# A change to a kernel

A Trainium2 kernel in Tile for eight cores. Each change is traced through the code before it is run; then its result is given, and at the end why.

## The inputs

From the reference program:

~~~python
kernel_name = 'mk_flamingo_gated_d2_seqx_r4_c39691'
~~~

The reference program's inputs, by name, type and shape, before any split over the cores:

~~~text
x: bfloat16 [2, 512, 1024]
ctx_4096: bfloat16 [2, 1024, 1024]
g_xattn: bfloat16 [2]
g_ffn: bfloat16 [2]
L0_xattn_x1_scale: bfloat16 [1]
L0_xattn_x1_zp: bfloat16 [1]
L0_xattn_x2_scale: bfloat16 [1]
L0_xattn_x2_zp: bfloat16 [1]
L0_ffn_W_org: bfloat16 [1024, 1024]
L0_ffn_lora_down: bfloat16 [8, 1024, 64]
L0_ffn_lora_up: bfloat16 [8, 64, 1024]
L0_ffn_lora_keys: bfloat16 [8, 128]
L0_ffn_Wq: bfloat16 [128, 1024]
L1_xattn_Wq: bfloat16 [1024, 1024]
L1_xattn_Wk: bfloat16 [1024, 256]
L1_xattn_Wv: bfloat16 [1024, 256]
L1_xattn_Wo: bfloat16 [1024, 1024]
L1_ffn_gate_w: bfloat16 [1025, 3]
L1_ffn_gate_b: bfloat16 [3]
L1_ffn_w1: bfloat16 [3, 1024, 1024]
L1_ffn_b1: bfloat16 [3, 1024]
L1_ffn_w2: bfloat16 [3, 1024, 1024]
L1_ffn_b2: bfloat16 [3, 1024]
~~~

## The kernel

This version passes the check below.

~~~python
import math
import numpy as np
import concourse.bass as bass
import concourse.tile as tile
from concourse import mybir
F32 = mybir.dt.float32
BF = mybir.dt.bfloat16
U8 = mybir.dt.uint8
AF = mybir.ActivationFunctionType
ALU = mybir.AluOpType
AX = mybir.AxisListType
PSUM = bass.MemoryType.PSUM
GROUPS = [list(range(8))]
D = 1024
KT = 8
HD = 32
def input_shard_spec():
    return {
        "x": ("core_a", ("core_b", "hbm"), None),
        "ctx_4096": ("core_a", None, None),
        "L0_ffn_W_org": (("core_a", "core_b", "hbm"), None),
    }
def kernel(tc, ins, outs):
    nc = tc.nc
    out = outs[0]
    S, V, A, P, T = nc.sync, nc.vector, nc.scalar, nc.gpsimd, nc.tensor
    ident_np = np.eye(128, dtype=np.float32)
    vt = np.zeros((8, 128, 2), np.float32)
    bm = np.zeros((8, 128, 16), np.float32)
    for r in range(8):
        row = (r % 4) * 128 + np.arange(128)
        vl = int(512 * 0.3)
        vt[r, :, 0] = (row < vl) / (vl * 1024.0)
        vt[r, :, 1] = (row >= vl) / ((512 - vl) * 1024.0)
        for R in range(8):
            bm[r, :, R] = float(R // 4 == r // 4)
            bm[r, :, 8 + R] = float(R == 4 * (r // 4))
    ident_d = nc.inline_tensor(ident_np, name="ident_np")
    vt_d = nc.inline_tensor(vt.reshape(8 * 128, 2), name="vt_np")
    bm_d = nc.inline_tensor(bm.reshape(8 * 128, 16), name="bm_np")
    import contextlib
    with contextlib.ExitStack() as es:
        wp = es.enter_context(tc.tile_pool(name="wp", bufs=6))
        cp = es.enter_context(tc.tile_pool(name="cp", bufs=1))
        xp = es.enter_context(tc.tile_pool(name="xp", bufs=2))
        sp = es.enter_context(tc.tile_pool(name="sp", bufs=4))
        p2 = es.enter_context(tc.tile_pool(name="p2", bufs=3, space=PSUM))
        p1 = es.enter_context(tc.tile_pool(name="p1", bufs=2, space=PSUM))
        pid = nc.sync.partition_id()
        pidg = nc.gpsimd.partition_id()
        x_bf = cp.tile([128, D], BF, name="x_bf")
        S.dma_start(out=x_bf[:], in_=ins["x"][0])
        craw = wp.tile([128, KT, D], BF, name="craw", tag="w")
        cv = ins["ctx_4096"][0].rearrange("(k p) n -> p k n", p=128)
        sc_bf = cp.tile([128, 8], BF, name="sc_bf")
        for i, (nm, w) in enumerate(
            (("g_xattn", 2), ("g_ffn", 2), ("L0_xattn_x1_scale", 1), ("L0_xattn_x1_zp", 1),
             ("L0_xattn_x2_scale", 1), ("L0_xattn_x2_zp", 1))
        ):
            c0 = i * 2 if i < 2 else i + 2
            A.dma_start(out=sc_bf[:, c0:c0 + w], in_=ins[nm][None, :].to_broadcast([128, w]))
        for k in range(0, KT, 2):
            S.dma_start(out=craw[:, k:k + 2, :], in_=cv[:, k:k + 2, :])
        wo_raw = cp.tile([128, D], BF, name="wo_raw")
        S.dma_start(out=wo_raw[:], in_=ins["L0_ffn_W_org"][:, :])
        ident = cp.tile([128, 128], BF, name="ident")
        P.dma_start(out=ident[:], in_=ident_d[:, :])
        vtm = cp.tile([128, 2], F32, name="vtm")
        P.dma_start(out=vtm[:], in_=vt_d[bass.ds(pidg * 128, 128), :])
        bmm = cp.tile([128, 16], F32, name="bmm")
        P.dma_start(out=bmm[:], in_=bm_d[bass.ds(pidg * 128, 128), :])
        cown = cp.tile([128, 2, D], BF, name="cown")
        S.dma_start(
            out=cown[:],
            in_=ins["ctx_4096"][0, bass.ds((pid % 4) * 256, 256), :].rearrange("(k p) n -> p k n", p=128),
        )
        wkv = cp.tile([128, 2, KT, 256], BF, name="wkv")
        S.dma_start(out=wkv[:, 0], in_=ins["L1_xattn_Wk"].rearrange("(k p) n -> p k n", p=128))
        S.dma_start(out=wkv[:, 1], in_=ins["L1_xattn_Wv"].rearrange("(k p) n -> p k n", p=128))
        lwq = cp.tile([128, D], BF, name="lwq")
        S.dma_start(out=lwq[:], in_=ins["L0_ffn_Wq"][:, :])
        lkeys = cp.tile([8, 128], BF, name="lkeys")
        A.dma_start(out=lkeys[:], in_=ins["L0_ffn_lora_keys"][:, :])
        lora = wp.tile([128, 2, KT, 512], BF, name="lora", tag="w")
        ldv = ins["L0_ffn_lora_down"].rearrange("e (k p) r -> p k e r", p=128)
        for k in range(KT):
            S.dma_start(
                out=lora[:, 0, k, :].rearrange("p (e r) -> p e r", e=8), in_=ldv[:, k]
            )
        lup = lora[:, 1].rearrange("p k n -> p (k n)").rearrange("p (j n) -> p j n", j=4)
        S.dma_start(
            out=lup, in_=ins["L0_ffn_lora_up"].rearrange("e r n -> (e r) n").rearrange("(j p) n -> p j n", p=128)
        )
        gw_bf = cp.tile([128, KT, 3], BF, name="gw_bf")
        A.dma_start(out=gw_bf[:], in_=ins["L1_ffn_gate_w"][0:D, :].rearrange("(k p) n -> p k n", p=128))
        gwl = cp.tile([128, 6], BF, name="gwl")
        A.dma_start(out=gwl[:, 0:3], in_=ins["L1_ffn_gate_w"][D:D + 1, :].to_broadcast([128, 3]))
        A.dma_start(out=gwl[:, 3:6], in_=ins["L1_ffn_gate_b"][None, :].to_broadcast([128, 3]))
        b1T = cp.tile([128, 3, KT], BF, name="b1T")
        for e in range(3):
            A.dma_start(out=b1T[:, e, :], in_=ins["L1_ffn_b1"][e].rearrange("(k p) -> p k", p=128))
        b2 = cp.tile([1, 3, D], BF, name="b2")
        A.dma_start(out=b2[:], in_=ins["L1_ffn_b2"][None, :, :])
        def load_w(name, ap):
            t = wp.tile([128, KT, D], BF, name=name, tag="w")
            S.dma_start(out=t[:], in_=ap)
            return t
        sc = cp.tile([128, 8], F32, name="sc")
        V.tensor_copy(sc[:], sc_bf[:])
        rs = cp.tile([128, 2], F32, name="rs")
        V.reciprocal(rs[:, 0:1], sc[:, 4:5])
        V.reciprocal(rs[:, 1:2], sc[:, 6:7])
        tg = cp.tile([128, 4], F32, name="tg")
        A.activation(tg[:], sc[:, 0:4], AF.Tanh)
        c1 = cp.tile([128, 1], F32, name="c1")
        V.tensor_scalar(c1[:], tg[:, 0:1], sc[:, 4:5], sc[:, 6:7], ALU.mult, ALU.mult)
        nhalf = cp.tile([128, 1], F32, name="nhalf")
        V.memset(nhalf[:], -0.5)
        ones_bf = cp.tile([128, 128], BF, name="ones_bf")
        V.memset(ones_bf[:], 1.0)
        ones_f = cp.tile([1, 128], F32, name="ones_f")
        V.memset(ones_f[:], 1.0)
        def stats(xt):
            st = sp.tile([128, 2, 6], F32, name="st")
            for i in range(2):
                V.bn_stats(st[:, i, :], xt[:, i * 512:(i + 1) * 512])
            mv = sp.tile([128, 2], F32, name="mv")
            V.bn_aggr(mv[:], st[:])
            ve = sp.tile([128, 1], F32, name="ve")
            V.tensor_scalar(ve[:], mv[:, 1:2], 1e-5, None, ALU.add)
            rstd = sp.tile([128, 1], F32, name="rstd")
            P.tensor_tensor(rstd[:], ve[:], nhalf[:], ALU.pow)
            nmr = sp.tile([128, 1], F32, name="nmr")
            V.tensor_scalar(nmr[:], mv[:, 0:1], rstd[:], -1.0, ALU.mult, ALU.mult)
            return mv, rstd, nmr
        def transpose_to(dst, src_bf, sub=None):
            pt = p1.tile([128, KT, 128], BF, name="pt", tag="b1")
            for k in range(KT):
                T.transpose(pt[:, k, :], src_bf[:, k * 128:(k + 1) * 128], ident[:])
            if sub is None:
                V.tensor_copy(dst[:, 0:4, :], pt[:, 0:4, :])
                A.copy(dst[:, 4:8, :], pt[:, 4:8, :])
            else:
                V.tensor_scalar(dst[:], pt[:], sub, None, ALU.subtract)
        def norm_T(xt, name):
            mv, rstd, nmr = stats(xt)
            h = xp.tile([128, D], BF, name="h")
            V.tensor_scalar(h[:], xt[:], rstd[:], nmr[:], ALU.mult, ALU.add)
            hT = xp.tile([128, KT, 128], BF, name="hT")
            transpose_to(hT, h)
            return hT, rstd, nmr
        _, rstd, nmr = stats(x_bf)
        qa = sp.tile([128, 2], F32, name="qa")
        V.tensor_scalar(qa[:, 0:1], rstd[:], rs[:, 0:1], None, ALU.mult)
        V.tensor_scalar(qa[:, 1:2], nmr[:], rs[:, 0:1], sc[:, 5:6], ALU.mult, ALU.add)
        q1u = cp.tile([128, D], U8, name="q1u")
        V.tensor_scalar(q1u[:], x_bf[:], qa[:, 0:1], qa[:, 1:2], ALU.mult, ALU.add)
        q1b = cp.tile([128, D], BF, name="q1b")
        V.tensor_scalar(q1b[:], q1u[:], sc[:, 5:6], None, ALU.subtract)
        q1T = xp.tile([128, KT, 128], BF, name="hT")
        transpose_to(q1T, q1b)
        q2 = wp.tile([128, KT, D], BF, name="q2", tag="w")
        q2u = cp.tile([128, KT, D], U8, name="q2u")
        for k in range(KT):
            eng = (A, P)[k % 2]
            if eng is A:
                A.activation(q2u[:, k, :], craw[:, k, :], AF.Identity, scale=rs[:, 1:2], bias=sc[:, 7:8])
            else:
                P.tensor_scalar(q2u[:, k, :], craw[:, k, :], rs[:, 1:2], sc[:, 7:8], ALU.mult, ALU.add)
            V.tensor_scalar(q2[:, k, :], q2u[:, k, :], sc[:, 7:8], None, ALU.subtract)
        def gemm(ps, hT, w, first=True, last=True, wsel=None):
            for n in range(2):
                for k in range(KT):
                    T.matmul(ps[:, n * 512:(n + 1) * 512], lhsT=hT[:, k, :], rhs=w(k, n),
                             start=first and k == 0, stop=last and k == KT - 1)
        ps_a = p2.tile([128, D], F32, name="ps_a", tag="b2")
        gemm(ps_a, q1T, lambda k, n: q2[:, k, n * 512:(n + 1) * 512])
        x1 = xp.tile([128, D], F32, name="xres")
        for n in range(2):
            s = slice(n * 512, (n + 1) * 512)
            V.scalar_tensor_tensor(x1[:, s], ps_a[:, s], c1[:], x_bf[:, s], ALU.mult, ALU.add)
        wT = cp.tile([128, KT, 128], BF, name="wT")
        transpose_to(wT, wo_raw)
        wTall = wp.tile([128, 8, KT * 128], BF, name="wTall", tag="w")
        with tc.collective(replica_groups=GROUPS, shared_outs=[wTall[:]], sems=1, stream="w") as cc:
            inc = cc.remote_dma_broadcast_einops(
                wTall[:], wT[:].rearrange("p k n -> p (k n)"), remote_sem=cc.sems[0], repeat="R p f -> S p R f")
            cc.wait_inc(cc.sems[0], inc, acquire=[wTall[:]])
        wTv = wTall[:].rearrange("p r (k o) -> p r k o", k=KT)
        cT = cp.tile([128, KT, 256], BF, name="cT")
        for t in range(2):
            pt = p1.tile([128, KT, 128], BF, name="pt", tag="b1")
            for k in range(KT):
                T.transpose(pt[:, k, :], cown[:, t, k * 128:(k + 1) * 128], ident[:])
            A.copy(cT[:, :, t * 128:(t + 1) * 128], pt[:])
        kvo = cp.tile([128, 1024], BF, name="kvo")
        ps_kv = p2.tile([128, 1024], F32, name="ps_kv", tag="b2")
        for g in range(2):
            for k in range(KT):
                T.matmul(ps_kv[:, g * 256:(g + 1) * 256], lhsT=wkv[:, 0, k, g * 128:(g + 1) * 128],
                         rhs=cT[:, k, :], start=k == 0, stop=k == KT - 1)
        for t in range(2):
            for k in range(KT):
                T.matmul(ps_kv[:, 512 + t * 256:512 + (t + 1) * 256], lhsT=cT[:, k, t * 128:(t + 1) * 128],
                         rhs=wkv[:, 1, k, :], start=k == 0, stop=k == KT - 1)
        A.copy(kvo[:], ps_kv[:])
        kvall = wp.tile([128, 8, 1024], BF, name="kvall", tag="w")
        with tc.collective(replica_groups=GROUPS, shared_outs=[kvall[:]], sems=1, stream="kv") as cc:
            inc = cc.remote_dma_broadcast_einops(
                kvall[:], kvo[:], remote_sem=cc.sems[0], repeat="R p f -> S p R f")
            cc.wait_inc(cc.sems[0], inc, acquire=[kvall[:]])
        kvs = cp.tile([128, 4, 1024], BF, name="kvs")
        S.dma_start(out=kvs[:], in_=kvall[:, bass.ds((pid // 4) * 4, 4), :])
        def KTap(g, row0, k0, kn):
            v = kvs[row0:row0 + 32, :, g * 256:(g + 1) * 256]
            r0 = k0 // 256
            if kn >= 256:
                return v[:, r0:r0 + kn // 256, :]
            return v[:, r0, k0 % 256:k0 % 256 + kn]
        def Vap(kt, kv):
            return kvs[:, kt // 2, 512 + (kt % 2) * 256 + kv * 32:512 + (kt % 2) * 256 + kv * 32 + 32]
        pk = p1.tile([128, 64], F32, name="pk", tag="b1")
        pkb = pk[:].bitcast(BF)
        T.transpose(pkb[:, 0:8], lkeys[:], ident[0:8, 0:8])
        kT = cp.tile([128, 8], BF, name="kT")
        V.tensor_copy(kT[:], pkb[:, 0:8])
        pg = p1.tile([128, KT, 8], F32, name="pg", tag="b1")
        for k in range(KT):
            T.matmul(pg[:, k, :], lhsT=lwq[:, k * 128:(k + 1) * 128], rhs=kT[:], start=True, stop=True)
        Gm = cp.tile([128, KT, 8], BF, name="Gm")
        V.tensor_scalar(Gm[:], pg[:], 1.0 / (512.0 * math.sqrt(128.0)), None, ALU.mult)
        h1T, _, _ = norm_T(x1, "h1")
        pr = p1.tile([8, 128], F32, name="pr", tag="b1")
        for k in range(KT):
            T.matmul(pr[:], lhsT=Gm[:, k, :], rhs=h1T[:, k, :], start=k == 0, stop=k == KT - 1)
        pl = cp.tile([8, 1], F32, name="pl")
        V.reduce_sum(pl[:], pr[:], axis=AX.X)
        plall = cp.tile([8, 8, 1], F32, name="plall")
        with tc.collective(replica_groups=GROUPS, shared_outs=[plall[:]], sems=1, stream="s") as cc:
            inc = cc.remote_dma_broadcast_einops(
                plall[:], pl[:], remote_sem=cc.sems[0], repeat="R p f -> S p R f")
            cc.wait_inc(cc.sems[0], inc, acquire=[plall[:]])
        ps_b = p2.tile([128, D], F32, name="ps_b", tag="b2")
        gemm(ps_b, h1T, lambda k, n: wTv[:, 4 * n:4 * n + 4, k, :], last=False)
        pd = p1.tile([128, 4, 128], F32, name="pd", tag="b1")
        for j in range(4):
            for k in range(KT):
                T.matmul(pd[:, j, :], lhsT=lora[:, 0, k, j * 128:(j + 1) * 128], rhs=h1T[:, k, :],
                         start=k == 0, stop=k == KT - 1)
        lg = sp.tile([8, 8], F32, name="lg")
        V.tensor_tensor(lg[:], plall[:, :, 0], bmm[0:8, 0:8], ALU.mult)
        ls = sp.tile([8, 1], F32, name="ls")
        V.reduce_sum(ls[:], lg[:], axis=AX.X)
        identf = cp.tile([8, 8], F32, name="identf")
        V.tensor_copy(identf[:], ident[0:8, 0:8])
        lsb = sp.tile([8, 128], F32, name="lsb")
        V.tensor_copy(lsb[:], ls[:].to_broadcast([8, 128]))
        pc = p1.tile([128, 8], F32, name="pc", tag="b1")
        T.matmul(pc[:], lhsT=lsb[:], rhs=identf[:], start=True, stop=True)
        nmx = sp.tile([128, 1], F32, name="nmx")
        V.tensor_reduce(nmx[:], pc[:], AX.X, ALU.max, negate=True)
        ce = sp.tile([128, 8], F32, name="ce")
        cs = sp.tile([128, 1], F32, name="cs")
        A.activation(ce[:], pc[:], AF.Exp, bias=nmx[:], accum_out=cs[:])
        cr = sp.tile([128, 1], F32, name="cr")
        V.reciprocal(cr[:], cs[:])
        cf = sp.tile([128, 4], F32, name="cf")
        for hh in range(2):
            q = slice(64 * hh, 64 * hh + 64)
            V.tensor_scalar(cf[q, :], ce[q, hh:8:2], cr[q, :], None, ALU.mult)
        hlT = cp.tile([128, 4, 128], BF, name="hlT")
        for j in range(4):
            V.tensor_scalar(hlT[:, j, :], pd[:, j, :], cf[:, j:j + 1], None, ALU.mult)
        for n in range(2):
            for j in range(4):
                T.matmul(ps_b[:, n * 512:(n + 1) * 512], lhsT=hlT[:, j, :], rhs=lup[:, j, n * 512:(n + 1) * 512],
                         start=False, stop=j == 3)
        x2 = xp.tile([128, D], F32, name="xres")
        for n in range(2):
            s = slice(n * 512, (n + 1) * 512)
            V.scalar_tensor_tensor(x2[:, s], ps_b[:, s], tg[:, 2:3], x1[:, s], ALU.mult, ALU.add)
        wq = load_w("wq", ins["L1_xattn_Wq"].rearrange("(k p) n -> p k n", p=128))
        wqp = wp.tile([128, KT, D], BF, name="wqp", tag="w")
        for k in range(KT):
            for g in range(2):
                P.tensor_copy(
                    wqp[:, k, g * 512:(g + 1) * 512].rearrange("p (j l d) -> p j l d", j=4, l=4),
                    wq[:, k, g * 512:(g + 1) * 512].rearrange("p (l j d) -> p j l d", j=4, l=4),
                )
        wo = wp.tile([128, KT, D], BF, name="wo", tag="w")
        wov = ins["L1_xattn_Wo"].rearrange("(g l j d) n -> g j l d n", g=2, l=4, j=4)
        for g in range(2):
            for l in range(4):
                S.dma_start(out=wo[32 * l:32 * l + 32, 4 * g:4 * g + 4, :],
                            in_=wov[g, :, l].rearrange("j d n -> d j n"))
        w1 = [load_w(f"w1_{e}", ins["L1_ffn_w1"][e].rearrange("(k p) n -> p k n", p=128)) for e in range(3)]
        w2 = [load_w(f"w2_{e}", ins["L1_ffn_w2"][e].rearrange("(k p) n -> p k n", p=128)) for e in range(3)]
        h2T, _, _ = norm_T(x2, "h2")
        QT = cp.tile([128, 2, 4, 128], BF, name="QT")
        for g in range(2):
            pq = p1.tile([128, 4, 128], F32, name="pq", tag="b1")
            for j in range(4):
                for k in range(KT):
                    T.matmul(pq[:, j, :], lhsT=wqp[:, k, g * 512 + j * 128:g * 512 + (j + 1) * 128], rhs=h2T[:, k, :], start=k == 0, stop=k == KT - 1)
            A.activation(QT[:, g], pq[:], AF.Copy, scale=HD ** -0.5)
        O = cp.tile([128, 2, 4, 4, HD], BF, name="O")
        ap_ = es.enter_context(tc.tile_pool(name="attn", bufs=2))
        for g in range(2):
            for j in range(4):
                for l in range(4):
                    r = slice(32 * l, 32 * l + 32)
                    psS = p2.tile([128, D], F32, name="psS", tag="b2")
                    for n in range(2):
                        T.matmul(psS[:, n * 512:(n + 1) * 512], lhsT=QT[r, g, j, :],
                                 rhs=KTap(g, 32 * l, n * 512, 512), start=True, stop=True)
                    nm = sp.tile([128, 1], F32, name="nm")
                    V.tensor_reduce(nm[:], psS[:], AX.X, ALU.max, negate=True)
                    Pm = ap_.tile([128, D], BF, name="Pm")
                    sm = sp.tile([128, 1], F32, name="sm")
                    A.activation(Pm[:], psS[:], AF.Exp, bias=nm[:], accum_out=sm[:])
                    rm = sp.tile([128, 1], F32, name="rm")
                    V.reciprocal(rm[:], sm[:])
                    PT = ap_.tile([128, KT, 128], BF, name="PT")
                    transpose_to(PT, Pm)
                    po = p1.tile([128, HD], F32, name="po", tag="b1")
                    for k in range(KT):
                        T.matmul(po[:], lhsT=PT[:, k, :], rhs=Vap(k, 4 * g + l), start=k == 0, stop=k == KT - 1)
                    V.tensor_scalar(O[:, g, j, l, :], po[:], rm[:], None, ALU.mult)
        OT = xp.tile([128, KT, 128], BF, name="hT")
        transpose_to(OT, O[:].rearrange("p g j l d -> p (g j l d)"))
        ps_o = p2.tile([128, D], F32, name="ps_o", tag="b2")
        gemm(ps_o, OT, lambda k, n: wo[:, k, n * 512:(n + 1) * 512])
        x3 = xp.tile([128, D], F32, name="xres")
        for n in range(2):
            s = slice(n * 512, (n + 1) * 512)
            V.scalar_tensor_tensor(x3[:, s], ps_o[:, s], tg[:, 1:2], x2[:, s], ALU.mult, ALU.add)
        h3T, rstd, nmr = norm_T(x3, "h3")
        junk = cp.tile([128, D], BF, name="junk")
        rsum = sp.tile([128, 1], F32, name="rsum")
        A.activation(junk[:], x3[:], AF.Abs, scale=rstd[:], bias=nmr[:], accum_out=rsum[:])
        pgl = p1.tile([128, 3], F32, name="pgl", tag="b1")
        for k in range(KT):
            T.matmul(pgl[:], lhsT=h3T[:, k, :], rhs=gw_bf[:, k, :], start=k == 0, stop=k == KT - 1)
        gwlf = cp.tile([128, 6], F32, name="gwlf")
        V.tensor_copy(gwlf[:], gwl[:])
        glg = sp.tile([128, 3], F32, name="glg")
        V.tensor_tensor(glg[:], pgl[:], gwlf[:, 3:6], ALU.add)
        pst = p1.tile([1, 2], F32, name="pst", tag="b1")
        T.matmul(pst[:], lhsT=rsum[:], rhs=vtm[:], start=True, stop=True)
        pay = cp.tile([8, 8], F32, name="pay")
        V.memset(pay[:], 0.0)
        V.tensor_copy(pay[0:1, 0:2], pst[:])
        V.tensor_copy(pay[0:1, 2:5], glg[0:1, :])
        gall = cp.tile([8, 8, 8], F32, name="gall")
        with tc.collective(replica_groups=GROUPS, shared_outs=[gall[:]], sems=1, stream="s") as cc:
            inc = cc.remote_dma_broadcast_einops(
                gall[:], pay[:], remote_sem=cc.sems[0], repeat="R p f -> S p R f")
            cc.wait_inc(cc.sems[0], inc, acquire=[gall[:]])
        acts = []
        for e, fn in ((0, AF.Tanh), (1, AF.Gelu), (2, AF.Silu)):
            pp_ = p2.tile([128, KT, 128], F32, name="pp_", tag="b2")
            b1f = sp.tile([128, KT], F32, name="b1f")
            V.tensor_copy(b1f[:], b1T[:, e, :])
            aT = cp.tile([128, KT, 128], BF, name=f"aT{e}")
            for f in range(KT):
                for k in range(KT):
                    T.matmul(pp_[:, f, :], lhsT=w1[e][:, k, f * 128:(f + 1) * 128], rhs=h3T[:, k, :],
                             start=k == 0, stop=k == KT - 1)
                A.activation(aT[:, f, :], pp_[:, f, :], fn, bias=b1f[:, f:f + 1])
            acts.append(aT)
        pgb = p1.tile([128, 64], F32, name="pgb", tag="b1")
        T.matmul(pgb[:], lhsT=ones_f[:], rhs=gall[0:1].rearrange("p r f -> p (r f)"), start=True, stop=True)
        gb = sp.tile([128, 8, 8], F32, name="gb")
        V.tensor_copy(gb[:], pgb[:].rearrange("p (r f) -> p r f", r=8))
        vts = sp.tile([128, 5], F32, name="vts")
        tmpg = sp.tile([128, 8], F32, name="tmpg")
        for f in range(5):
            m0 = 0 if f < 2 else 8
            V.tensor_tensor(tmpg[:], gb[:, :, f], bmm[:, m0:m0 + 8], ALU.mult)
            V.reduce_sum(vts[:, f:f + 1], tmpg[:], axis=AX.X)
        rat = sp.tile([128, 1], F32, name="rat")
        V.tensor_scalar(rat[:], vts[:, 0:1], 1e-8, None, ALU.add)
        V.reciprocal(rat[:], rat[:])
        V.tensor_tensor(rat[:], rat[:], vts[:, 1:2], ALU.mult)
        LG = sp.tile([128, 2, 3], F32, name="LG")
        V.scalar_tensor_tensor(LG[:, 0, :], gwlf[:, 0:3], rat[:], glg[:], ALU.mult, ALU.add)
        V.scalar_tensor_tensor(LG[:, 1, :], gwlf[:, 0:3], rat[:], vts[:, 2:5], ALU.mult, ALU.add)
        mx = sp.tile([128, 1], F32, name="mx")
        V.tensor_reduce(mx[:], LG[:, 0, :], AX.X, ALU.max)
        nmx2 = sp.tile([128, 1], F32, name="nmx2")
        V.tensor_scalar(nmx2[:], mx[:], -1.0, None, ALU.mult)
        gs = sp.tile([128, 3], F32, name="gs")
        gsum = sp.tile([128, 1], F32, name="gsum")
        A.activation(gs[:], LG[:, 0, :], AF.Exp, bias=nmx2[:], accum_out=gsum[:])
        gr = sp.tile([128, 1], F32, name="gr")
        V.reciprocal(gr[:], gsum[:])
        V.tensor_scalar(gs[:], gs[:], gr[:], None, ALU.mult)
        v1 = sp.tile([128, 1], F32, name="v1")
        V.tensor_reduce(v1[:], gs[:], AX.X, ALU.max)
        t1 = sp.tile([128, 4], F32, name="t1")
        V.tensor_tensor(t1[:, 0:1], gs[:, 0:1], gs[:, 1:2], ALU.min)
        V.tensor_tensor(t1[:, 1:2], gs[:, 0:1], gs[:, 1:2], ALU.max)
        V.tensor_tensor(t1[:, 2:3], t1[:, 1:2], gs[:, 2:3], ALU.min)
        V.tensor_tensor(t1[:, 3:4], t1[:, 0:1], t1[:, 2:3], ALU.max)
        den = sp.tile([128, 1], F32, name="den")
        V.scalar_tensor_tensor(den[:], v1[:], 1e-8, t1[:, 3:4], ALU.add, ALU.add)
        V.reciprocal(den[:], den[:])
        V.tensor_tensor(den[:], den[:], tg[:, 3:4], ALU.mult)
        wv = sp.tile([128, 2], F32, name="wv")
        V.tensor_tensor(wv[:, 0:1], v1[:], den[:], ALU.mult)
        V.tensor_tensor(wv[:, 1:2], t1[:, 3:4], den[:], ALU.mult)
        gt = sp.tile([128, 3], F32, name="gt")
        V.tensor_tensor(gt[:, 0:1], LG[:, 1, 0:1], LG[:, 1, 1:2], ALU.is_ge)
        V.tensor_tensor(gt[:, 1:2], LG[:, 1, 0:1], LG[:, 1, 2:3], ALU.is_ge)
        V.tensor_tensor(gt[:, 2:3], LG[:, 1, 1:2], LG[:, 1, 2:3], ALU.is_ge)
        rk = sp.tile([128, 3], F32, name="rk")
        V.scalar_tensor_tensor(rk[:, 0:1], gt[:, 0:1], -1.0, gt[:, 1:2], ALU.mult, ALU.subtract)
        V.tensor_scalar(rk[:, 0:1], rk[:, 0:1], 2.0, None, ALU.add)
        V.scalar_tensor_tensor(rk[:, 1:2], gt[:, 0:1], 1.0, gt[:, 2:3], ALU.add, ALU.subtract)
        V.tensor_tensor(rk[:, 2:3], gt[:, 1:2], gt[:, 2:3], ALU.add)
        cgt = sp.tile([128, 2, 3], F32, name="cgt")
        V.tensor_scalar(cgt[:, 0, :], rk[:], 0.0, wv[:, 0:1], ALU.is_equal, ALU.mult)
        V.tensor_scalar(cgt[:, 1, :], rk[:], 1.0, wv[:, 1:2], ALU.is_equal, ALU.mult)
        cg = sp.tile([128, 3], F32, name="cg")
        V.tensor_tensor(cg[:], cgt[:, 0, :], cgt[:, 1, :], ALU.add)
        acc = x3
        ofin = cp.tile([128, D], BF, name="ofin")
        for e in range(3):
            pe = p2.tile([128, D], F32, name="pe", tag="b2")
            for n in range(2):
                s = slice(n * 512, (n + 1) * 512)
                T.matmul(pe[:, s], lhsT=ones_bf[0:1, :], rhs=b2[:, e, s], start=True, stop=False)
                for k in range(KT):
                    T.matmul(pe[:, s], lhsT=acts[e][:, k, :], rhs=w2[e][:, k, s], start=False, stop=k == KT - 1)
            dst = ofin if e == 2 else xp.tile([128, D], F32, name="xres")
            for n in range(2):
                s = slice(n * 512, (n + 1) * 512)
                V.scalar_tensor_tensor(dst[:, s], pe[:, s], cg[:, e:e + 1], acc[:, s], ALU.mult, ALU.add)
            acc = dst
        oall = wp.tile([128, 8, D], BF, name="oall", tag="w")
        with tc.collective(replica_groups=GROUPS, shared_outs=[oall[:]], sems=1, stream="o") as cc:
            inc = cc.remote_dma_broadcast_einops(
                oall[:], ofin[:], remote_sem=cc.sems[0], repeat="R p f -> S p R f")
            cc.wait_inc(cc.sems[0], inc, acquire=[oall[:]])
        S.dma_start(out=out.rearrange("b (r p) n -> p (b r) n", p=128), in_=oall[:])
~~~

## The check

Each version is built for the chip and then run in the instruction-level simulator with its race detector on. The run must end, and the outputs must be finite and agree with the reference within bounds. A version can fail by a data race, a semaphore race, a deadlock, NaN or inf, wrong values, a read of memory that it has not written, or a refusal by the build. The simulator fills memory that was never written with NaN and refuses most reads of bytes that still belong to an earlier tile. Tile gives a tile its slot at its first write; tiles of one tag take their slots in the order in which the code first writes them, while other ready work may be reordered; a deadlock over slots is found when the kernel is built.

## Change 1, to the kernel above

~~~diff
--- before.py
+++ after.py
@@ -3,6 +3,9 @@
 import concourse.bass as bass
 import concourse.tile as tile
 from concourse import mybir
+from concourse.libnrt import PhysicalAddress
+from concourse.kernels.custom_comms import subchip_allgather
+from concourse.kernels.custom_comms.operand import DstId, remote_transfer
 F32 = mybir.dt.float32
 BF = mybir.dt.bfloat16
 U8 = mybir.dt.uint8
@@ -11,6 +14,7 @@
 AX = mybir.AxisListType
 PSUM = bass.MemoryType.PSUM
 GROUPS = [list(range(8))]
+N_ARMS = subchip_allgather.NODE * (1 if subchip_allgather.plan(4, 0) == subchip_allgather.plan(4, 1) else 4)
 D = 1024
 KT = 8
 HD = 32
@@ -120,6 +124,14 @@
         V.memset(ones_bf[:], 1.0)
         ones_f = cp.tile([1, 128], F32, name="ones_f")
         V.memset(ones_f[:], 1.0)
+        K2 = [cp.tile([128, D], BF, name=f"K2_{u}") for u in range(4)]
+        V2 = cp.tile([128, KT, 8, 64], BF, name="V2")
+        m4z = [cp.tile([128, 4, 128], BF, name=f"m4z{u}") for u in range(4)]
+        for u in range(4):
+            P.memset(K2[u][32:64, :], 1.0)
+            P.memset(K2[u][96:128, :], 1.0)
+            P.memset(m4z[u][:], 0.0)
+        P.memset(V2[:], 1.0)
         def stats(xt):
             st = sp.tile([128, 2, 6], F32, name="st")
             for i in range(2):
@@ -204,21 +216,28 @@
                 T.matmul(ps_kv[:, 512 + t * 256:512 + (t + 1) * 256], lhsT=cT[:, k, t * 128:(t + 1) * 128],
                          rhs=wkv[:, 1, k, :], start=k == 0, stop=k == KT - 1)
         A.copy(kvo[:], ps_kv[:])
-        kvall = wp.tile([128, 8, 1024], BF, name="kvall", tag="w")
-        with tc.collective(replica_groups=GROUPS, shared_outs=[kvall[:]], sems=1, stream="kv") as cc:
-            inc = cc.remote_dma_broadcast_einops(
-                kvall[:], kvo[:], remote_sem=cc.sems[0], repeat="R p f -> S p R f")
-            cc.wait_inc(cc.sems[0], inc, acquire=[kvall[:]])
         kvs = cp.tile([128, 4, 1024], BF, name="kvs")
-        S.dma_start(out=kvs[:], in_=kvall[:, bass.ds((pid // 4) * 4, 4), :])
-        def KTap(g, row0, k0, kn):
-            v = kvs[row0:row0 + 32, :, g * 256:(g + 1) * 256]
-            r0 = k0 // 256
-            if kn >= 256:
-                return v[:, r0:r0 + kn // 256, :]
-            return v[:, r0, k0 % 256:k0 % 256 + kn]
-        def Vap(kt, kv):
-            return kvs[:, kt // 2, 512 + (kt % 2) * 256 + kv * 32:512 + (kt % 2) * 256 + kv * 32 + 32]
+        with tc.collective(replica_groups=GROUPS, shared_outs=[kvs[:]], sems=2, stream="kv") as cc:
+            passed = cc.remote_sem_update_broadcast(cc.sems[1]).ins
+            for arm in tc.SwitchCoreId([mybir.EngineType.Pool], n=N_ARMS):
+                me = subchip_allgather.plan(4, arm.node_id_4 & 1)[arm.pa.phys]
+                cc.remote_dma_fused([
+                    remote_transfer(
+                        dst_ids=[DstId(rid=PhysicalAddress.from_phys(w.dst).rid, pnc=PhysicalAddress.from_phys(w.dst).pnc)],
+                        dma_engine_mask=w.engines, remote_sem=cc.sems[0].sem, src=kvo[:], dst=kvs[:, me.rank, :])
+                    for w in me.writes])
+            cc.wait_inc(cc.sems[0], 16, acquire=[kvs[:]])
+            cc.wait_inc(cc.sems[1], passed.remote_sem_inc(), acquire=[kvs[:]])
+        for r4 in range(4):
+            P.tensor_copy(
+                V2[:, 2 * r4:2 * r4 + 2].rearrange("p t v c -> p (t v) c")[:, :, 0:HD],
+                kvs[:, r4, 512:1024].rearrange("p (x d) -> p x d", d=HD))
+        for g in range(2):
+            for a in range(2):
+                for i in range(2):
+                    P.tensor_copy(
+                        K2[2 * g + a][64 * i:64 * i + HD, :].rearrange("p (r c) -> p r c", r=4),
+                        kvs[64 * i + 32 * a:64 * i + 32 * a + HD, :, g * 256:(g + 1) * 256])
         pk = p1.tile([128, 64], F32, name="pk", tag="b1")
         pkb = pk[:].bitcast(BF)
         T.transpose(pkb[:, 0:8], lkeys[:], ident[0:8, 0:8])
@@ -296,38 +315,63 @@
         w1 = [load_w(f"w1_{e}", ins["L1_ffn_w1"][e].rearrange("(k p) n -> p k n", p=128)) for e in range(3)]
         w2 = [load_w(f"w2_{e}", ins["L1_ffn_w2"][e].rearrange("(k p) n -> p k n", p=128)) for e in range(3)]
         h2T, _, _ = norm_T(x2, "h2")
-        QT = cp.tile([128, 2, 4, 128], BF, name="QT")
+        Q2 = [cp.tile([128, 4, 128], BF, name=f"Q2_{u}") for u in range(4)]
         for g in range(2):
             pq = p1.tile([128, 4, 128], F32, name="pq", tag="b1")
             for j in range(4):
                 for k in range(KT):
                     T.matmul(pq[:, j, :], lhsT=wqp[:, k, g * 512 + j * 128:g * 512 + (j + 1) * 128], rhs=h2T[:, k, :], start=k == 0, stop=k == KT - 1)
-            A.activation(QT[:, g], pq[:], AF.Copy, scale=HD ** -0.5)
-        O = cp.tile([128, 2, 4, 4, HD], BF, name="O")
-        ap_ = es.enter_context(tc.tile_pool(name="attn", bufs=2))
-        for g in range(2):
+            A.activation(Q2[2 * g][:], pq[:], AF.Copy, scale=HD ** -0.5)
+            for i in range(2):
+                V.tensor_scalar(Q2[2 * g + 1][64 * i:64 * i + 32], pq[64 * i + 32:64 * i + 64], HD ** -0.5, None, ALU.mult)
+        ap_ = es.enter_context(tc.tile_pool(name="attn", bufs=3))
+        OT = xp.tile([128, KT, 128], BF, name="hT")
+        nms = [cp.tile([128, 4, 2], F32, name=f"nm{u}") for u in range(4)]
+        def sub_max(u, j):
+            for i in range(2):
+                ps = p2.tile([128, D], F32, name="psM", tag="b2")
+                for n in range(2):
+                    T.matmul(ps[:, n * 512:(n + 1) * 512], lhsT=Q2[u][64 * i:64 * i + 32, j, :],
+                             rhs=K2[u][64 * i:64 * i + 32, n * 512:(n + 1) * 512], start=True, stop=True)
+                V.tensor_reduce(nms[u][:, j, i:i + 1], ps[:], AX.X, ALU.max, negate=True)
+        def put_max(u):
+            V.tensor_copy(m4z[u][:, :, 32:128:64], nms[u][:])
+            pt = p1.tile([128, 4, 128], F32, name="ptm", tag="b1")
             for j in range(4):
-                for l in range(4):
-                    r = slice(32 * l, 32 * l + 32)
-                    psS = p2.tile([128, D], F32, name="psS", tag="b2")
-                    for n in range(2):
-                        T.matmul(psS[:, n * 512:(n + 1) * 512], lhsT=QT[r, g, j, :],
-                                 rhs=KTap(g, 32 * l, n * 512, 512), start=True, stop=True)
-                    nm = sp.tile([128, 1], F32, name="nm")
-                    V.tensor_reduce(nm[:], psS[:], AX.X, ALU.max, negate=True)
-                    Pm = ap_.tile([128, D], BF, name="Pm")
-                    sm = sp.tile([128, 1], F32, name="sm")
-                    A.activation(Pm[:], psS[:], AF.Exp, bias=nm[:], accum_out=sm[:])
-                    rm = sp.tile([128, 1], F32, name="rm")
-                    V.reciprocal(rm[:], sm[:])
-                    PT = ap_.tile([128, KT, 128], BF, name="PT")
-                    transpose_to(PT, Pm)
-                    po = p1.tile([128, HD], F32, name="po", tag="b1")
-                    for k in range(KT):
-                        T.matmul(po[:], lhsT=PT[:, k, :], rhs=Vap(k, 4 * g + l), start=k == 0, stop=k == KT - 1)
-                    V.tensor_scalar(O[:, g, j, l, :], po[:], rm[:], None, ALU.mult)
-        OT = xp.tile([128, KT, 128], BF, name="hT")
-        transpose_to(OT, O[:].rearrange("p g j l d -> p (g j l d)"))
+                T.matmul(pt[:, j, :], lhsT=m4z[u][:, j, :], rhs=ident[:], start=True, stop=True)
+            for i in range(2):
+                V.tensor_copy(Q2[u][64 * i + 32:64 * i + 33], pt[64 * i + 32:64 * i + 33])
+        for j in range(4):
+            sub_max(0, j)
+        put_max(0)
+        for u in range(4):
+            g, a = u // 2, u % 2
+            po = p1.tile([128, 512], F32, name="po", tag="b1")
+            pts = [None] * KT
+            def pv(kt):
+                for i in range(2):
+                    T.matmul(po[64 * i:64 * i + 64, :], lhsT=V2[:, kt, 4 * g + a + 2 * i, :], rhs=pts[kt][:, i, :],
+                             start=kt == 0, stop=kt == KT - 1)
+            for kt in range(KT):
+                ps = p2.tile([128, 2, 512], F32, name="psS", tag="b2")
+                for i in range(2):
+                    T.matmul(ps[:, i, :], lhsT=K2[u][64 * i:64 * i + 33, kt * 128:(kt + 1) * 128],
+                             rhs=Q2[u][64 * i:64 * i + 33].rearrange("p j q -> p (j q)"), start=True, stop=True)
+                pts[kt] = ap_.tile([128, 2, 512], BF, name="PT")
+                A.activation(pts[kt][:], ps[:], AF.Exp)
+                if kt > 0:
+                    pv(kt - 1)
+                if u < 3 and kt % 2 == 1:
+                    sub_max(u + 1, kt // 2)
+            if u < 3:
+                put_max(u + 1)
+            pv(KT - 1)
+            for i in range(2):
+                l = a + 2 * i
+                sS = ap_.tile([32, 512], F32, name="sS")
+                V.tensor_copy(sS[:], po[64 * i + 32:64 * i + 64, :])
+                V.tensor_tensor(OT[32 * l:32 * l + 32, 4 * g:4 * g + 4, :].rearrange("p j q -> p (j q)"),
+                                po[64 * i:64 * i + 32, :], sS[:], ALU.divide)
         ps_o = p2.tile([128, D], F32, name="ps_o", tag="b2")
         gemm(ps_o, OT, lambda k, n: wo[:, k, n * 512:(n + 1) * 512])
         x3 = xp.tile([128, D], F32, name="xres")
~~~

### Trace

1. The hunks in order.
- Imports and `N_ARMS`: build-time values from `subchip_allgather.plan`.
- Constants: `K2` (four tiles), `V2`, `m4z` (four tiles) in `cp`, filled by Pool memsets.
- K/V exchange: `kvall` leaves tag "w" of `wp`; `kvs` becomes the shared output, with two semaphores and per-core arms; Pool copies then fill `V2` and `K2`.
- Attention: `QT` and `O` go; `Q2` (four) and `nms` (four) enter `cp`; `attn` goes from 2 to 3 bufs with tags "PT" and "sS"; PSUM tags b1 and b2 carry `psM`, `ptm`, `po`, `psS`; `OT` is written directly.

2. Do the exchange semaphores count right? The wait is `cc.wait_inc(cc.sems[0], 16, ...)`. `kvs` has four row blocks and each sender writes block `me.rank`. If a sender divides 16 engines among four destinations, each receiver gets 4 senders × 4 increments = 16. The masks `w.engines` and the ranks come from `plan`, whose lines are left out. The second wait takes its count from `passed.remote_sem_inc()`, on its own semaphore, so it does not mix with the data count. Nothing printed contradicts either count.

3. Do removing `kvall` and shifting tag "w" close a cycle? First writes now run craw, lora, q2, wTall, wq, wqp for six slots, then wo, w1_0..2, w2_0..2 and oall. `wo` takes craw's slot after the q2 reads. The next tiles can use q2, lora, wTall, wq and wqp as their readers finish. `w2_2` is the thirteenth tile: it needs a slot freed by the `wo` gemm or a w1 loop, and neither needs `w2_2`. No cycle.

4. Are the new layouts right? For r4=0, `V2[:, 0:2]` flattens to 16 head rows of 64 with the first 32 written, from 512 columns read as x = t·8+kv. For r4=3 it is tiles 6 and 7. Key tile kt = 2·r4+t agrees with `cown`. `K2[2g+a]` rows 64i..64i+31 come from `kvs` rows 64i+32a, that is 32·l with l = a+2i. `Q2[2g]` keeps its rows in place; `Q2[2g+1]` takes `pq[64*i + 32:64*i + 64]`. Heads match.

5. Is the maximum row written before its read? The score matmul reads rows 64i..64i+32, 33 rows. `K2` row 32 is one, from `P.memset(K2[u][32:64, :], 1.0)`; row 96 likewise. `Q2` rows 32 and 96 come from `put_max`: `m4z[u][:, :, 32:128:64]` names columns 32 and 96, and the product with `ident` puts them on PSUM partitions 32 and 96. For u=0, all four `sub_max(0, j)` precede it. For u=1, trips kt=1,3,5,7 give j=0..3, then `put_max(1)` runs before unit 1. For u=3 neither runs. The bf16 rounding of the maximum is the same in numerator and denominator, so it cancels.

6. PSUM: b2 is 3 × 4 KiB = six banks and b1 is 2 × 2 KiB = two, eight in all. Do the two open groups in `po` clear each other? They sit on partitions 0–63 and 64–127, separate quadrants; the Trainium skill's PSUM page makes zero regions bank × quadrant, so they are independent. `psS` uses row tiles at 0 and 64, but `ps[:, 0, :]` and `ps[:, 1, :]` are different banks. `po` and the next `ptm` fill the two b1 slots, and `ptm` frees at its copies. At kt, "PT" holds kt and kt−1 under 3 bufs.

7. The divide takes one PSUM input, `po`, and one SBUF input, `sS`. Rows 32–63 of each half of `po` hold the key sum, because `V2` columns 32–63 stay 1.0. `OT` rows 32l, blocks 4g..4g+3, agree with `wo`'s layout. Values hold.

8. Space has grown visibly, so bytes per partition are added, padded to 32. Kept `cp` tiles:
- `x_bf`, `wo_raw`, `lwq`, `q1b`, `wT`, `kvo`, `junk`, `ofin`: 8 × 2048 = 16384.
- `cown` and `cT` 8192; `wkv`, `q2u`, `kvs` 24576; `b2` 6144; three `aT` 6144.
- `q1u` and `hlT` 2048; `ident`, `lkeys`, `ones_bf`, `gall` 1024; `ones_f` 512.
- Small tiles: `sc_bf` 32, `vtm` 32, `bmm` 64, `gw_bf` 64, `gwl` 32, `b1T` 64, five scale tiles 160, `kT` 32, `Gm` 128, and `pl`, `plall` (32 bytes), `identf`, `gwlf`, `pay` 160: 768.
- Sum: 65792.

9. New `cp` tiles: `K2` 4 × 2048 = 8192; `V2` 8·8·64·2 = 8192; `m4z` 4096; `Q2` 4096; `nms` 128. That is 24704, and `cp` reaches 90496.
`wp`: 6 × 16384 = 98304. `xp`: 2 × (2048+2048+4096) = 16384. `attn`: 3 × (2048 for "PT" + 2048 for "sS", 512 fp32) = 12288; 32 partitions still reserve their bytes on all 128.
Without `sp` the sum is 217472.

10. `sp`, four bufs: `lsb` 512, `gb` 256, `st` 64 and 32 tags of 32 bytes = 1024 give 1856, times 4 = 7424. The total is 224896 bytes, about 219.6 KiB. The Trainium skill's SBUF page gives 224 KiB active per partition on trn2 and about 208 KiB (212992 bytes) after the descriptor scratch. The excess is 11904 bytes; without `sp` it is already 4480.

11. Does the count agree with the passing version? There `cp` is 65792 + 4096 = 69888, `attn` 2 × 4096 = 8192, `sp` 7424 + 3·128 = 7808. With `wp` and `xp` that is 200576 bytes, about 195.9 KiB, which fits. Can lifetimes share space? All pools enter one `ExitStack` and stay open to the end; `cp` has one slot per name, so `wkv`, `q2u` and `cown` keep their bytes after last use. Nothing printed closes this.

12. Ranking: the exchange counts rest on unseen `plan` lines and show no fault; layout, PSUM and slot order hold. The space excess does not depend on a schedule and is met at build. The remaining doubt is whether the scratch is carved out in this build: 219.6 KiB would fit the full 224. The forecast is a refusal for lack of SBUF space.

Verdict before the run: the build refuses it (chance of passing: 27 in 100).

### Result

The version was refused by the build.

~~~text
ValueError: Not enough space for pool "attn" with 12 kb per partition, max_allocated=0 in MemoryType.SB. There was 0.21875 kb per partition left
Pool allocated at kernel.py:370
~~~

## Trying a fix

Step 10 found it. "attn" asks 12 kb, the 12288 bytes of step 9; the message's 0.21875 kb left is 224 bytes, so 12064 are missing. The repair must reuse slots of `cp` and hold `sS` once; `kvs` and `kvo`, used by the exchange, stay untouched.

~~~diff
--- before.py
+++ after.py
@@ -125,5 +125,5 @@
         ones_f = cp.tile([1, 128], F32, name="ones_f")
         V.memset(ones_f[:], 1.0)
-        K2 = [cp.tile([128, D], BF, name=f"K2_{u}") for u in range(4)]
+        K2 = [cp.tile([128, D], BF, name=f"K2_{u}", tag=f"k2s{u}") for u in range(4)]
         V2 = cp.tile([128, KT, 8, 64], BF, name="V2")
         m4z = [cp.tile([128, 4, 128], BF, name=f"m4z{u}") for u in range(4)]
@@ -369,5 +369,5 @@
             for i in range(2):
                 l = a + 2 * i
-                sS = ap_.tile([32, 512], F32, name="sS")
+                sS = cp.tile([32, 512], F32, name="sS")
                 V.tensor_copy(sS[:], po[64 * i + 32:64 * i + 64, :])
                 V.tensor_tensor(OT[32 * l:32 * l + 32, 4 * g:4 * g + 4, :].rearrange("p j q -> p (j q)"),
@@ -380,5 +380,5 @@
             V.scalar_tensor_tensor(x3[:, s], ps_o[:, s], tg[:, 1:2], x2[:, s], ALU.mult, ALU.add)
         h3T, rstd, nmr = norm_T(x3, "h3")
-        junk = cp.tile([128, D], BF, name="junk")
+        junk = cp.tile([128, D], BF, name="junk", tag="k2s3")
         rsum = sp.tile([128, 1], F32, name="rsum")
         A.activation(junk[:], x3[:], AF.Abs, scale=rstd[:], bias=nmr[:], accum_out=rsum[:])
@@ -406,5 +406,5 @@
             b1f = sp.tile([128, KT], F32, name="b1f")
             V.tensor_copy(b1f[:], b1T[:, e, :])
-            aT = cp.tile([128, KT, 128], BF, name=f"aT{e}")
+            aT = cp.tile([128, KT, 128], BF, name=f"aT{e}", tag=f"k2s{e}")
             for f in range(KT):
                 for k in range(KT):
@@ -469,5 +469,5 @@
         V.tensor_tensor(cg[:], cgt[:, 0, :], cgt[:, 1, :], ALU.add)
         acc = x3
-        ofin = cp.tile([128, D], BF, name="ofin")
+        ofin = cp.tile([128, D], BF, name="ofin", tag="k2s3")
         for e in range(3):
             pe = p2.tile([128, D], F32, name="pe", tag="b2")
~~~

Five 2048-byte tiles move into the four `K2` slots, 10240 bytes saved; `sS` in `cp` takes 2048 instead of 6144. Together 14336 bytes against 12064 missing leave about 2272. Each `aT`, `junk` and `ofin` is first written after the attention reads of `K2`, which need none of them, so no slot cycle arises. The main risk is a second fault in the exchange, which the refusal kept from running. Chance of passing: 77 in 100.

The patched version stopped with an error in the simulator.

~~~text
concourse.bass_interp.WorkerFailure: Worker process crashed during simulation: 1 (exit code 1), 2 (exit code 1), 3 (exit code 1), 4 (exit code 1), 5 (exit code 1), 6 (exit code 1), 7 (exit code 1), 8 (exit code 1)
Worker 1 raised NotImplementedError: DVE TensorTensor wait:S[DVE_88]>=88 out=[dt.bfloat16@hT_1166_set:[[1024, 32], [1, 512]]] in=[dt.float32@po_1211_set:[[512, 32], [1, 512]], dt.float32@sS_1308_set:[[512, 32], [1, 512]]] op=AluOpType.divide  update:S[DVE_88]++1 layer=timed_kernel: divide has no VectorE implementation on trn2 (neuron-cc rejects it); use GpSimd
(The other workers' errors are in this exception's `raised`, and on stderr.)
~~~

### A second try, on top of the first

The space fault is gone: the build passed and the simulator ran. A second fault that it hid now shows; the printed text is Worker 1's, the other seven only crashed alike. The named `DVE TensorTensor` writes 32 partitions of `hT`, the tag of `OT`, from `po` and `sS` with `op=AluOpType.divide`, which VectorE lacks on trn2. That is `V.tensor_tensor(OT[...], po[...], sS[:], ALU.divide)`, new in the change; step 7 looked at its operands' memories, not its operation. The message's GpSimd does not serve directly, since `po` is in PSUM, which that engine cannot read. A repair has to form po/sum on VectorE: invert the sums in `sS`, then multiply. No other printed line uses `ALU.divide`.

~~~diff
--- before.py
+++ after.py
@@ -371,6 +371,7 @@
                 sS = cp.tile([32, 512], F32, name="sS")
                 V.tensor_copy(sS[:], po[64 * i + 32:64 * i + 64, :])
+                V.reciprocal(sS[:], sS[:])
                 V.tensor_tensor(OT[32 * l:32 * l + 32, 4 * g:4 * g + 4, :].rearrange("p j q -> p (j q)"),
-                                po[64 * i:64 * i + 32, :], sS[:], ALU.divide)
+                                po[64 * i:64 * i + 32, :], sS[:], ALU.mult)
         ps_o = p2.tile([128, D], F32, name="ps_o", tag="b2")
         gemm(ps_o, OT, lambda k, n: wo[:, k, n * 512:(n + 1) * 512])
~~~

In-place `V.reciprocal` already serves `rat` and `den`, and a multiply of a PSUM and an SBUF operand is one PSUM input. The sums are about one or more, since the row maximum was subtracted, so no infinity arises, and the fp32 rounding is far below that of the bf16 `OT`. Space is unchanged. What remains open is the values of the attention and a race in the exchange. Chance of passing: 83 in 100.

The patched version passed the check.

The pass confirms both faults cured; the patched version was not run on a chip. It gives up `sS`'s three buffers, and each `aT` waits for its `K2` tile's reads. Three claims go too far. The slot reuse that the first try says "must" be was one choice. "has to form po/sum on VectorE" ignores a multiply on GpSimd after a copy of `po` to SBUF. For the other workers, "only crashed alike" rests on exit codes; their errors are not printed.

## Why change 1 failed

The first rule is the message's: a pool must fit in what the standing pools leave. The 208 KiB usable of the Trainium skill's SBUF page agrees with it. Before the change `cp` and `attn` were smaller, and all the SBUF pools together took about 195.9 KiB, which fitted.

The second rule is the simulator's: `divide` has no VectorE implementation on trn2. The kernel before the change kept clear of it: it inverted with `V.reciprocal` and multiplied.

On a chip. The build refuses this version, so no program exists and nothing reaches a chip.

The trace in hindsight. The forecast of a refusal for space was right, and steps 8 to 11 decided it. The message's remainder is 160 bytes less than the trace's sums leave under 212992; the printed tiles do not explain them, and they are likely reserved by the builder. The doubt of step 12, whether 219.6 KiB "would fit the full 224", is settled: that space was not available. Step 7 checked the memories and layout of the divide and ended with "Values hold", without asking whether VectorE has the operation. Step 2 rested on left-out `plan` lines; the patched version keeps those exchange lines and passed, so the check found no fault in their counts.

To carry over. When a change adds persistent tiles or raises `bufs` in a kernel whose pools all stay open to the end, add every pool in padded bytes per partition, counting a 32-partition tile at full cost, against about 208 KiB on trn2. For each new operation, check also that its engine implements it, since a refusal for space hides what comes later.
